# A change to a kernel

A Trainium2 kernel in raw Bass. Each change is traced through the code before it is run; then its result is given, and at the end why.

## The inputs

From the reference program:

~~~python
kernel_name = 'mk_xattn_ffn_d4_seqx_r8_d59ff1'
~~~

The reference program's inputs, by name, type and shape:

~~~text
x: float32 [4, 256, 128]
ctx_1024: float32 [4, 64, 128]
fside_SxS2_0: float32 [256, 64]
mask_BxS_bf1: bool [4, 256]
L0_xattn_Wq: float32 [128, 128]
L0_xattn_Wk: float32 [128, 128]
L0_xattn_Wv: float32 [128, 128]
L0_xattn_Wo: float32 [128, 128]
L0_ffn_Wr: float32 [128, 8]
L0_ffn_W1: float32 [8, 128, 512]
L0_ffn_W2: float32 [8, 512, 128]
L1_xattn_fm_w: float32 [8, 8]
L1_xattn_fm_b: float32 [8]
L1_xattn_fc_w: float32 [128, 256]
L1_xattn_fc_b: float32 [128]
L1_ffn_gate_w: float32 [16, 128]
L1_ffn_Wg: float32 [16, 512, 128]
L1_ffn_Wu: float32 [16, 512, 128]
L1_ffn_Wd: float32 [16, 128, 512]
L1_ffn_Sg: float32 [256, 128]
L1_ffn_Su: float32 [256, 128]
L1_ffn_Sd: float32 [128, 256]
L2_xattn_W_q: float32 [128, 128]
L2_xattn_W_k: float32 [128, 128]
L2_xattn_W_v: float32 [128, 128]
L2_xattn_W_o: float32 [128, 128]
L2_ffn_Wr: float32 [128, 16]
L2_ffn_Wg: float32 [16, 128, 64]
L2_ffn_Wu: float32 [16, 128, 64]
L2_ffn_Wd: float32 [16, 64, 128]
L2_ffn_Sg: float32 [128, 128]
L2_ffn_Su: float32 [128, 128]
L2_ffn_Sd: float32 [128, 128]
L3_xattn_Wq: float32 [16, 128, 64]
L3_xattn_Wk: float32 [16, 128, 64]
L3_xattn_Wv: float32 [16, 128, 64]
L3_xattn_Wo: float32 [1024, 128]
L3_ffn_router_w: float32 [8, 128]
L3_ffn_gate_w: float32 [8, 352, 128]
L3_ffn_up_w: float32 [8, 352, 128]
L3_ffn_down_w: float32 [8, 128, 352]
~~~

## The kernel

This version passes the check below. Parts that the changes do not touch are left out, as marked.

~~~python
import math
from contextlib import ExitStack
import concourse.bass as bass
from concourse import mybir
ALU = mybir.AluOpType
ACT = mybir.ActivationFunctionType
AX = mybir.AxisListType
F32 = mybir.dt.float32
BF16 = mybir.dt.bfloat16
I32 = mybir.dt.int32
U8 = mybir.dt.uint8
P = 128
D = 128
TOK = 1024
T = TOK // P
# ... lines 16 to 36 left out
def build(nc, x_in, ctxT, fside, qmask, aw0, aw1, fmT, fmb, fcb, aw2, aw3,
          wr0, wr1, wr2, wr3, fw0, fw1, fw2, fw3, sh1, sh2, out):
    with ExitStack() as ctx:
# ... lines 40 to 42 left out
        def S(name):
            if name not in sems:
                sems[name] = ctx.enter_context(nc.semaphore(name.replace(" ", "_")))
            return sems[name]
        bank = [ctx.enter_context(nc.psum_tensor(f"bank{i}", [P, 512], F32)) for i in range(8)]
# ... lines 48 to 67 left out
        zero_bf = sb("zero_bf", [P, 512], BF16)
# ... lines 69 to 237 left out
        def _(sp):
            x_t = x_in.rearrange("(t p) d -> p t d", p=P)
            sp.dma_start(x[:, 0:4, :], x_t[:, 0:4, :]).then_inc(S("x_in"), 16)
# ... lines 241 to 280 left out
            for p in range(2):
                sp.wait_ge(S(f"sent{p}"), 2 * 5 * 16)
# ... lines 283 to 302 left out
            for p in range(2):
                sp.wait_ge(S(f"sent{p}"), 160 + 8 * 16)
            xd_odd_t = xd_odd.rearrange("(t p) d -> p t d", p=P)
            for h, landed in enumerate(("x_in", "x_back")):
# ... lines 307 to 318 left out
            sp.wait_ge(S("rows_out"), 16 * T)
# ... lines 320 to 324 left out
        def _(pool):
# ... lines 326 to 340 left out
            def later_constants():
# ... lines 342 to 352 left out
                chain(pool.memset(zero_bf[:, :], 0.0))
# ... lines 354 to 431 left out
            def experts0():
# ... lines 433 to 439 left out
                def scatter(p, k):
                    pool.wait_ge(S("eo"), 5 * p + k + 1)
                    pool.indirect_dma_start(yd, bass.IndirectOffsetOnAxis(to_row[:, 5 * p + k:5 * p + k + 1], 0),
                                            eo0[:, 5 * (p % 2) + k, :], None, bounds_check=2 * TOK - 1, oob_is_err=False
                                            ).then_inc(S(f"sent{p % 2}"), 16)
# ... lines 445 to 450 left out
            def experts1():
# ... lines 452 to 456 left out
                def scatter_add(e):
                    pool.wait_ge(S("eo"), 20 + e + 1)
                    if e >= 2:
                        pool.wait_ge(S(f"sent{e % 2}"), 160 + 16 * (e // 2))
                    pool.indirect_dma_start(xd_odd if e % 2 else xd, bass.IndirectOffsetOnAxis(idx[:, e:e + 1], 0), eo[:, e % 3, :], None,
                                            compute_op=ALU.add).then_inc(S(f"sent{e % 2}"), 16)
# ... lines 463 to 506 left out
            for t in range(T):
                pool.indirect_dma_start(sdram, bass.IndirectOffsetOnAxis(pos[:, t:t + 1], 0), rows[:, t, :], None
                                        ).then_inc(S("rows_out"), 16)
# ... lines 510 to 514 left out
        def _(pe):
# ... lines 516 to 530 left out
                    pe.transpose(bank[2][:, 0:D], aw2_sb[:, 0, :], ident[:, :]).then_inc(S("wqT_mm"), 1)
                    for b in range(B):
                        mm = pe.matmul(bank[1][:, b * D:(b + 1) * D], ctx_dup[:, b].rearrange("p s k -> p (s k)"), aw2_sb[:, 2, :],
                                       start=True, stop=True)
                    mm.then_inc(S("vproj"), 1)
                elif layer == 0:
                    pe.wait_ge(S("aw0_in"), 32)
                    pe.matmul(bank[0][:, 0:BK], aw0_sb[:, 1, :], ctx_sb[:, :], start=True, stop=True).then_inc(S("proj"), 1)
                    keys0(0)
                    pe.wait_ge(S("ctx_in"), 48)
                    for b in range(B):
                        mm = pe.matmul(bank[3][:, b * D:(b + 1) * D], ctx_dup[:, b].rearrange("p s k -> p (s k)"), aw0_sb[:, 2, :],
                                       start=True, stop=True)
                    mm.then_inc(S("vproj"), 1)
                elif layer == 1:
                    pe.wait_ge(S("fm2"), 1)
                    for c in range(2):
                        pe.matmul(bank[c][:, 0:BK], fm2[:, c].rearrange("p h s e -> p (h s e)"), ctx_sb[:, :],
                                  start=True, stop=True).then_inc(S("proj"), 1)
                    for b in range(B):
                        pe.matmul(bank[2 + b][:, 0:256], ctx_dup[:, b].rearrange("p s k -> p (s k)"),
                                  fm2[:, :].rearrange("p c h s e -> p (c h s e)"), start=True, stop=True).then_inc(S("vproj"), 1)
            def values3():
                def proj(c):
                    if c >= 2:
                        pe.wait_ge(S("projT"), c - 1)
                    pe.matmul(bank[c % 2][:, 0:BK], aw3_sb[:, 2, c, :], ctx_sb[:, :], start=True, stop=True).then_inc(S("proj"), 1)
                def out(c):
                    pe.wait_ge(S("kblk"), 4 + c + 1)
                    if c >= 2:
                        pe.wait_ge(S("a_sb"), 6 + c - 1)
                    for b in range(B):
                        mm = pe.matmul(bank[2 + c % 2][:, b * D:(b + 1) * D], kblk[:, c % 2, b * P:(b + 1) * P],
                                       aw3_sb[:, 3, c, :], start=True, stop=True)
                    mm.then_inc(S("kmm"), 1)
                return proj, out
            def values3_first():
                proj, out = values3()
                pe.wait_ge(S("aw3_in"), 16)
                proj(0)
                proj(1)
                out(0)
                proj(2)
            def values3_beside(i):
                proj, out = values3()
                for c in ((), (), (3, 4), (), (), (5, 6), (), (), (7,), ())[i]:
                    proj(c)
                if i not in (2, 5, 8):
                    out((1, 2, None, 3, 4, None, 5, 6, None, 7)[i])
            def keys3():
                def proj(c):
                    if c >= 2:
                        pe.wait_ge(S("projT"), 11 + c - 1)
                    pe.matmul(bank[3 + c % 2][:, 0:BK], aw3_sb[:, 1, c, :], ctx_sb[:, :], start=True, stop=True).then_inc(S("proj"), 1)
                def out(c):
                    q = c // 2
                    if c == 2:
                        pe.wait_ge(S("projT"), 10 + 1)
                    if c % 2 == 0 and q >= 2:
                        pe.wait_ge(S("a_sb"), 14 + 2 * (q - 1))
                    pe.wait_ge(S("projT"), 11 + c + 1)
                    for s in range(2):
                        rows3 = slice(64 * s, 64 * s + 64)
                        mm = pe.matmul(bank[((5, 6), (7, 0))[q % 2][s]][:, (c % 2) * BK:(c % 2 + 1) * BK], aw3_sb[rows3, 0, c, :],
                                       kT3[rows3, c % 4, :], start=True, stop=True)
                        if c % 2:
                            mm.then_inc(S("kmm"), 1)
                proj(0)
                proj(1)
                for c in range(8):
                    out(c)
                    if c + 2 < 8:
                        proj(c + 2)
            def attention(layer):
# ... lines 605 to 610 stand in the diff
                    pe.wait_ge(S("a_sb"), 2)
                    pe.wait_ge(S("kblk"), 4)
                def turn_x(g, j):
                    pe.wait_ge(S("at_lg"), g + 1)
                    pe.wait_ge(S("at_xn"), g + 3)
                    pe.transpose(bank[2 * j][:, 0:P], xa[:, j, :], ident[:, :]).then_inc(S("at_xT"), 1)
                def scores(g, j, b):
                    pe.wait_ge(S("at_xTc"), g + 3)
                    for c in range(2):
                        mm = pe.matmul(bank[2 * j + c][:, :], xaT[:, j, :], A[:, b, 8 * c:8 * c + 8, :].rearrange("p h k -> p (h k)"),
                                       start=True, stop=True)
                    mm.then_inc(S("at_s"), 1)
                def turn(g, j):
                    if layer == 3:
                        pe.wait_ge(S("pnorm"), g - G0 + 1)
                    else:
                        pe.wait_ge(S("at_p"), g + 3)
                    for half in range(2):
                        pe.wait_ge(S("at_ptc"), 2 * g + 3 + half)
                        for q in range(4):
                            c = 4 * half + q
                            mm = pe.transpose(bank[4 + half][:, q * P:(q + 1) * P],
                                              pr[:, j, 2 * c:2 * c + 2, :].rearrange("p h k -> p (h k)"), ident[:, :])
                        mm.then_inc(S("at_pt"), 1)
                def values(g, j, b):
                    pe.wait_ge(S("at_res"), g + 1)
                    for half in range(2):
                        pe.wait_ge(S("at_ptc"), 2 * g + 5 + half)
                        for q in range(4):
                            c = 4 * half + q
                            lhs = PT[:, j, half, q * P:(q + 1) * P]
                            if layer == 3:
                                mm = pe.matmul(bank[6 + j][:, 0:D], lhs, VP3[:, b, c, :], start=(c == 0), stop=(c == PAIRS - 1))
                            else:
                                n = 2 * (nd + 1)
                                mm = pe.matmul(bank[6 + j][:, c * n:(c + 1) * n], lhs,
                                               vview(layer)[:, b, c].rearrange("p s n -> p (s n)"), start=True, stop=True)
                    mm.then_inc(S("at_o"), 1)
                def turn_out(g, j):
                    pe.wait_ge(S("at_on"), g + 3)
                    for c in range(nd // 8):
                        mm = pe.transpose(bank[6 + j][:, c * P:(c + 1) * P], on[:, j, c * P:(c + 1) * P], ident[:, :])
                    mm.then_inc(S("at_ot"), 1)
                def project(g, j):
                    pe.wait_ge(S("at_otc"), g + 3)
                    y = bank[6 + j][:, 256:256 + D]
                    pe.matmul(y, onT[:, j, 0:P], aw0_sb[:, 3, :], start=True, stop=True).then_inc(S("at_y"), 1)
                back = 1 if layer == 3 else 0
                for t in range(-2, T + 1):
                    if layer == 0 and t == -1:
                        keys0(1)
                    if t + 2 < T:
                        turn_x(G0 + t + 2, t % 2)
                    if layer == 0 and t == -1:
                        pe.wait_ge(S("v_sb"), 2)
                    if layer == 0 and t == 0:
                        pe.wait_ge(S("a_sb"), 6)
                    if 0 <= t - back < T:
                        turn(G0 + t - back, (t - back) % 2)
                    if t + 2 < T:
                        scores(G0 + t + 2, t % 2, (t + 2) // 2)
                    if layer != 3 and t >= 1:
                        turn_out(G0 + t - 1, (t - 1) % 2)
                    if 0 <= t - back < T:
                        values(G0 + t - back, (t - back) % 2, (t - back) // 2)
# ... lines 676 to 681 stand in the diff
                def query(b):
                    if b:
                        pe.wait_ge(S("mxT1"), b)
                    for k in range(2):
                        pe.wait_ge(S("xb2"), 2 * b + k + 1)
                        mm = pe.transpose(bank[4][:, k * P:(k + 1) * P], xb1[:, b % 2, k, :], ident[:, :])
                    mm.then_inc(S("xT2_mm"), 1)
                def features(b):
                    pe.wait_ge(S("xbT2"), b + 1)
                    for c in range(2):
                        mm = pe.matmul(bank[5][:, c * 256:(c + 1) * 256], fm2[:, c].rearrange("p h s e -> p (h s e)"), xbT1[:, b % 2, :],
                                       start=True, stop=True)
                    mm.then_inc(S("q2_mm"), 1)
                def row_scores(b):
                    pe.wait_ge(S("qT2"), b + 1)
                    for k in range(2):
                        for c in range(2):
                            if k:
                                pe.wait_ge(S("mx1"), 4 * b + c + 1)
                            pe.matmul(bank[4 + c][:, :], qf1[:, b % 2, c, k * P:(k + 1) * P],
                                      A[:, b, 8 * c:8 * c + 8, :].rearrange("p h k -> p (h k)"), start=True, stop=True).then_inc(S("s1_mm"), 1)
                def turn_max(b):
                    pe.wait_ge(S("mx1"), 4 * b + 4)
                    for k in range(2):
                        mm = pe.transpose(bank[4][:, k * P:(k + 1) * P], mx1[:, k].rearrange("p i g -> p (i g)"), ident[:, :])
                    mm.then_inc(S("mxT1_mm"), 1)
                def scores(b):
                    pe.wait_ge(S("mxT1"), b + 1)
                    for r in range(2):
                        for i in range(4):
                            if r == 0 and b >= 1:
                                pe.wait_ge(S("exp2"), 4 * (b - 1) + i + 1)
                            rows = slice(32 * i, 32 * i + 32)
                            pe.matmul(bank[i][:, r * 256:(r + 1) * 256],
                                      A[rows, b, 8 * r + 2 * i:8 * r + 2 * i + 2, :].rearrange("p h k -> p (h k)"),
                                      qf1[rows, b % 2, r, :], start=True, stop=False)
                        for i in range(4):
                            rows = slice(32 * i, 32 * i + 32)
                            mm = pe.matmul(bank[i][:, r * 256:(r + 1) * 256], less[rows, r].rearrange("p s k -> p (s k)"),
                                           mxT1[rows, b % 2, :], start=False, stop=True)
                            if r == 1:
                                mm.then_inc(S("s2_mm"), 1)
                def values(b):
                    if b >= 1:
                        pe.wait_ge(S("ob2"), b)
                        pe.wait_ge(S("res2"), 2 * b)
                    for dst, den in ((bank[6], False), (bank[7], True)):
                        for c in range(2):
                            for i in range(4):
                                if not den and c == 0:
                                    pe.wait_ge(S("exp2"), 4 * b + i + 1)
                                w = ones1[:, :, :] if den else vb1[:, b, 4 * c + i]
                                mm = pe.matmul(dst[32 * i:32 * i + 32, c * 256:(c + 1) * 256], w.rearrange("p s n -> p (s n)"),
                                               pe2[b % 2][:, i, c * 256:(c + 1) * 256], start=True, stop=True, skip_group_check=True)
                    mm.then_inc(S("o2_mm"), 1)
                def project(b):
                    pe.wait_ge(S("ob2"), b + 1)
                    for k in range(2):
                        y = bank[7][:, k * D:(k + 1) * D]
                        for c in range(2):
                            pe.matmul(y, ob1[b % 2][:, c, k * P:(k + 1) * P], aw1_sb[:, c, :], start=(c == 0), stop=False)
                        mm = pe.matmul(y, ones_row[:, :], fcb_row[:, :], start=False, stop=True)
                    mm.then_inc(S("y2_mm"), 1)
                query(0)
                features(0)
                row_scores(0)
                turn_max(0)
                for b in range(-1, B):
                    if b + 2 < B:
                        query(b + 2)
                    if b + 1 < B:
                        scores(b + 1)
                    if b >= 0:
                        project(b)
                    if b + 2 < B:
                        features(b + 2)
                        row_scores(b + 2)
                    if b + 1 < B:
                        values(b + 1)
                    if b + 2 < B:
                        turn_max(b + 2)
            def attention2():
                pe.wait_ge(S("wqT"), 1)
                keys3()
                def query(b):
                    for k in range(2):
                        pe.wait_ge(S("xb2"), 8 + 2 * b + k + 1)
                        if k == 0 and b >= 1:
                            pe.wait_ge(S("xbT2"), 4 + b)
                        mm = pe.transpose(bank[4][:, k * P:(k + 1) * P], xb2[:, b % 2, k, :], ident[:, :])
                    mm.then_inc(S("xT2_mm"), 1)
                    pe.wait_ge(S("xbT2"), 4 + b + 1)
                    if b >= 1:
                        pe.wait_ge(S("qT2"), 4 + b)
                    pe.matmul(bank[5][:, 0:256], wqT[:, :], xbT2[:, b % 2, :], start=True, stop=True).then_inc(S("q2_mm"), 1)
                def scores(b):
                    pe.wait_ge(S("qT2"), 4 + b + 1)
                    for r in range(2):
                        for i in range(4):
                            if r == 0 and b >= 1:
                                pe.wait_ge(S("exp2"), 16 + 4 * (b - 1) + i + 1)
                            rows = slice(32 * i, 32 * i + 32)
                            mm = pe.matmul(bank[i][:, r * 256:(r + 1) * 256], kb2[rows, b, r, :, :].rearrange("p s k -> p (s k)"),
                                           qT2[rows, b % 2, :], start=True, stop=True)
                            if r == 1:
                                mm.then_inc(S("s2_mm"), 1)
                def values(b):
                    pe.wait_ge(S("clip2"), 2 * b + 2)
                    if b >= 1:
                        pe.wait_ge(S("ob2"), 4 + b)
                    for c0, den in ((0, False), (256, True)):
                        for r in range(2):
                            for j in range(4):
                                w = ones2[:, r, :] if den else vb2[:, b, j, r, :]
                                mm = pe.matmul(bank[6][32 * j:32 * j + 32, c0:c0 + 256], w, pe2[b % 2][:, j, r * 256:(r + 1) * 256],
                                               start=(r == 0), stop=(r == 1), skip_group_check=True)
                    mm.then_inc(S("o2_mm"), 1)
                def project(b):
                    pe.wait_ge(S("ob2"), 4 + b + 1)
                    if b >= 1:
                        pe.wait_ge(S("res2"), 8 + 2 * b)
                    for k in range(2):
                        mm = pe.matmul(bank[7][:, k * D:(k + 1) * D], ob2[:, b % 2, k * P:(k + 1) * P], aw2_sb[:, 3, :],
                                       start=True, stop=True)
# ... lines 806 to 811 stand in the diff
                pe.wait_ge(S("v2"), 4)
                for b in range(B):
                    if b + 1 < B:
                        scores(b + 1)
                    values(b)
                    if b + 2 < B:
                        query(b + 2)
                    project(b)
            def normed(layer):
                for t in range(T):
                    pe.wait_ge(S("f_xn"), T * layer + t + 1)
                    src = rows[:, t, 0:P] if layer == 3 else xn[:, t, :]
                    mm = pe.transpose(bank[t // 4][:, (t % 4) * P:(t % 4 + 1) * P], src, ident[:, :])
                    if t % 4 == 3:
                        mm.then_inc(S("f_xT"), 1)
                pe.wait_ge(S("wr_in"), 64)
                for t in range(T):
                    if t % 4 == 0:
                        pe.wait_ge(S("f_xTc"), 2 * layer + t // 4 + 1)
                    mm = pe.matmul(bank[5 if layer < 3 else 2][:, t * E[layer]:(t + 1) * E[layer]], xnT[:, t * P:(t + 1) * P], wr_sb[layer][:, :],
                                   start=True, stop=True)
                mm.then_inc(S("router"), 1)
            def ranks(flags, n, e):
                pe.matmul(bank[5][:, 0:n], tri_bf[:, :], flags[:, 0:n], start=True, stop=False)
                for k in range(1, T):
                    mm = pe.matmul(bank[5][:, k * e:n], ones_bf[:, :], flags[:, 0:n - k * e], start=False, stop=(k == T - 1))
                return mm
            def search(layer):
                n, e = NP[layer], E[layer]
                for i in range(DIGITS):
                    pe.wait_ge(S("compared"), DIGITS * layer + i + 1)
                    for t in range(T):
                        mm = pe.matmul(bank[4][:, 0:7 * e], ones_bf[:, :], ind[:, t, 0:7 * e], start=(t == 0), stop=(t == T - 1))
                    mm.then_inc(S("counted"), 1)
                    if layer == 0:
                        values3_beside(i)
                    if layer == 1:
                        shared1_beside(i)
                pe.wait_ge(S("tied"), layer + 1)
                for t in range(T):
                    pe.matmul(bank[4][:, 0:e], ones_bf[:, :], above[:, t * e:(t + 1) * e], start=(t == 0), stop=(t == T - 1))
# ... lines 853 to 858 stand in the diff
            def add_out(layer):
                pe.wait_ge(S("f_yT"), 2)
                for t in range(T):
                    mm = pe.transpose(bank[t // 4][:, (t % 4) * P:(t % 4 + 1) * P],
                                      yT[:, t // 4, (t % 4) * P:(t % 4 + 1) * P], ident[:, :])
                    if t % 4 == 3:
                        mm.then_inc(S("f_out"), 1)
            def gated_steps(layer, steps, q0, wg, wu, wd, src, flag):
                ns = len(steps)
                def up(s):
                    m, n, k = steps[s]
                    r = s % 2
                    pe.wait_ge(S(f"h{layer}"), q0 + (s + CREDIT - 1))
                    pe.matmul(bank[2 * r][0:k, :], wg(m), src[:, n * 512:(n + 1) * 512], start=True, stop=True)
                    pe.matmul(bank[2 * r + 1][0:k, :], wu(m), src[:, n * 512:(n + 1) * 512],
                              start=True, stop=True).then_inc(S(f"gu{layer}"), 1)
                def down(s):
                    m, n, k = steps[s]
                    pe.wait_ge(S(f"h{layer}"), q0 + (s + CREDIT + 1))
                    mm = pe.matmul(bank[6 + n][:, :], wd(m)[0:k, :], hh[0:k, s % 2, :], start=False, stop=flag and s >= ns - 1,
                                   skip_group_check=True)
                    mm.then_inc(S(f"down{layer}"), 1)
                return up, down
            def experts0():
                pe.wait_ge(S("large"), 1)
                pe.wait_ge(S("b_p"), 1)
                pe.wait_ge(S("num_t"), 1)
                for g in range(2):
                    for t in range(T):
                        mm = pe.matmul(bank[5][0:96, g * P:(g + 1) * P], large[0][:, t, 4 * g:4 * g + 4, :].rearrange("p e c -> p (e c)"),
                                       b_num[:, t, g].rearrange("p k e c -> p (k e c)"), start=(t == 0), stop=(t == T - 1))
                mm.then_inc(S("tok_mm"), 1)
                pe.wait_ge(S("spread"), 1)
                for g in range(2):
# ... lines 893 to 898 stand in the diff
                    for k in blocks:
                        if k % 3 == 0:
                            pe.wait_ge(S(f"gathered{2 * p + k // 3}"), (3 - k // 3) * 16)
                        mm = pe.transpose(bank[2 + k // 3][:, (k % 3) * P:(k % 3 + 1) * P], xgr0[:, 5 * p + k, 0:D], ident[:, :])
                        if k % 2 == 0 and k:
                            mm.then_inc(S("x_T"), 1)
                def up(s):
                    e, m = divmod(s, 4)
                    if m == 0:
                        pe.wait_ge(S(f"w_in{e % 4}"), 16 * (e // 4 + 1))
                        pe.wait_ge(S("x_Tc"), e + 1)
                    if s >= 2:
                        pe.wait_ge(S("x_h"), s - 1)
                    cols = slice((e % 2) * CAP[0], (e % 2 + 1) * CAP[0])
                    pe.matmul(bank[s % 2][:, 0:CAP[0]], wring[:, e % 4, m * P:(m + 1) * P], xgT0[:, (e // 2) % 2, cols],
                              start=True, stop=True).then_inc(S("x_up"), 1)
                def down(s):
                    e, m = divmod(s, 4)
                    pe.wait_ge(S("x_h"), s + 1)
                    if m == 0 and e >= 2:
                        pe.wait_ge(S("yT0"), e - 1)
                    pe.matmul(bank[6 + e % 2][:, 0:CAP[0]], wring[:, e % 4, 512 + m * P:512 + (m + 1) * P], hh[:, s % 4, 0:CAP[0]],
                              start=(m == 0), stop=(m == 3)).then_inc(S("x_down"), 1)
                def turn_out(e):
                    pe.wait_ge(S("yT0"), e + 1)
                    p, blocks = e // 2, ((0, 1), (2, 3, 4))[e % 2]
                    if p:
                        pe.wait_ge(S("eo"), 5 * (p - 1) + blocks[-1] + 1)
                    for i, k in enumerate(blocks):
                        mm = pe.transpose(bank[4 + e % 2][:, i * P:(i + 1) * P], yT0[:, k * P:(k + 1) * P], ident[:, :])
                    mm.then_inc(S("y0_T"), 1)
                pe.wait_ge(S("a_sb"), 6 + 8)
                turn_in(0, (0, 1, 2))
                for s in range(32):
                    if s == 2:
                        turn_in(0, (3, 4))
                    if s % 8 == 6 and s // 8 + 1 < 4:
                        turn_in(s // 8 + 1, range(5))
                    up(s)
                    if s >= 2:
                        down(s - 2)
                    if s >= 6 and s % 4 == 2:
                        turn_out((s - 6) // 4)
                down(30)
                down(31)
                turn_out(7)
            def experts2():
                open_sums()
                def up(q, wg, wu, u):
                    r, cols = q % 2, slice((q % 2) * 512, (q % 2 + 1) * 512)
                    pe.wait_ge(S("h2"), q + (CREDIT - 1))
                    pe.matmul(bank[2 * r][:, :], wg, xnT[:, cols], start=True, stop=True)
                    if u is not None:
                        pe.matmul(bank[4 + r][:, :], pair_of[:, u, :, :].rearrange("p s m -> p (s m)"), gT3[:, cols],
                                  start=True, stop=True)
                    pe.matmul(bank[2 * r + 1][:, :], wu, xnT[:, cols], start=True, stop=True).then_inc(S("gu2"), 1)
                def down(q, wd):
                    pe.wait_ge(S("h2"), q + (CREDIT + 1))
                    pe.matmul(bank[6 + q % 2][:, :], wd, hh[:, q % 2, :], start=False, stop=False,
                              skip_group_check=True).then_inc(S("down2"), 1)
# ... lines 959 to 964 stand in the diff
                mm.then_inc(S("gates_T"), 1)
                down(0, sh2_sb[:, 2, :])
                down(1, sh2_sb[:, 2, :])
                pe.wait_ge(S("gT3"), 1)
                for q in range(2, 18):
                    u = (q - 2) // 2
                    w = wring[:, u % 2, :]
                    if q % 2 == 0:
                        pe.wait_ge(S(f"w_in{u % 2}"), 16 * (u // 2 + (LOADS[2][u % 2] + 1)))
                    up(q, w[:, 0:P], w[:, P:2 * P], u)
                    if q > 2:
                        down(q - 1, wring[:, ((q - 3) // 2) % 2, 2 * P:3 * P])
                down(17, wring[:, 1, 2 * P:3 * P])
            def experts3():
                n = NP[3]
                pe.wait_ge(S("chosen"), 1)
                for t in range(T):
                    pe.matmul(bank[4][:, 0:8], ones_bf[:, :], oh_bf[:, t * 8:(t + 1) * 8], start=(t == 0), stop=(t == T - 1))
                ranks(oh_bf, n, 8).then_inc(S("places"), 1)
# ... lines 984 to 989 stand in the diff
                        pe.wait_ge(S("x_Tc"), 24 + b - 1)
                    pe.transpose(bank[b % 2][:, 0:P], slots[:, b, 0:P], ident[:, :]).then_inc(S("x_T"), 1)
                def up(b):
                    pe.wait_ge(S("x_Tc"), 24 + b + 1)
                    if b >= 2:
                        pe.wait_ge(S("x_sg"), 16 + b - 1)
                    pe.matmul(bank[2 + b % 2][:, 0:F3_I], x3T[:, b % 2, :], w3[:, bass.ds(base[b], F3_I)], start=True, stop=True)
                    if b >= 2:
                        pe.wait_ge(S("x_h"), 48 + b - 1)
                    pe.matmul(bank[4 + b % 2][:, 0:F3_I], x3T[:, b % 2, :], w3[:, bass.ds(base[b] + F3_I, F3_I)],
                              start=True, stop=True).then_inc(S("x_up"), 1)
                def turn_hidden(b):
                    pe.wait_ge(S("x_h"), 48 + b + 1)
                    if b:
                        pe.wait_ge(S("x_hTc"), 16 + b)
                    for m in range(3):
                        mm = pe.transpose(bank[6][:, m * P:(m + 1) * P], h3[:, b % 2, m * P:(m + 1) * P], ident[:, :])
                    mm.then_inc(S("x_hT"), 1)
                def down(b):
                    pe.wait_ge(S("x_hTc"), 16 + b + 1)
                    if b:
                        pe.wait_ge(S("eo"), 36 + b)
                    for m in range(3):
                        mm = pe.matmul(bank[7][:, 0:D], hT3[:, b % 2, m * P:(m + 1) * P],
                                       w3[:, bass.ds(base[b] + (2 * F3_I + m * P), D)], start=(m == 0), stop=(m == 2))
                    mm.then_inc(S("x_down"), 1)
                turn_in(0)
                up(0)
                turn_in(1)
                for b in range(BLOCKS):
                    turn_hidden(b)
                    if b + 1 < BLOCKS:
                        up(b + 1)
                    if b + 2 < BLOCKS:
                        turn_in(b + 2)
                    down(b)
            def shared1():
                def up(s, which):
                    m, n = s % 2, s // 2
                    if s >= 2:
                        pe.wait_ge(S("sg1") if which == 0 else S("h1"), s - 1)
                    mm = pe.matmul(bank[2 * m + which][:, :], sh1_sb[:, 2 * which + m, :], xnT[:, n * 512:(n + 1) * 512], start=True, stop=True)
                    if which == 1:
                        mm.then_inc(S("gu1"), 1)
                def down(t):
                    pe.wait_ge(S("h1"), 2 * (t // 4) + 2)
                    for m in range(2):
                        mm = pe.matmul(bank[6 + t // 4][:, (t % 4) * P:(t % 4 + 1) * P],
                                       hh[:, 2 * (t // 4) + m, (t % 4) * P:(t % 4 + 1) * P], sh1_sb[:, 4 + m, :],
                                       start=(m == 0), stop=(m == 1), skip_group_check=True)
                    if t % 4 == 3:
                        mm.then_inc(S("down1"), 1)
                return up, down
            def shared1_first():
                up, down = shared1()
                pe.wait_ge(S("sh_in"), 32)
                for s in range(2):
                    up(s, 0)
                    up(s, 1)
            def shared1_beside(i):
                up, down = shared1()
                if i < 4:
                    up(2 + i // 2, i % 2)
                elif i < 8:
                    down(2 * i - 8)
                    down(2 * i - 7)
            def experts1():
                out = bank[5][:, 0:256]
                def ab(v, t):
                    return v[:, t].rearrange("p e c -> p (e c)")
                pe.wait_ge(S("large"), 2)
                pe.wait_ge(S("a_p"), 1)
                for t in range(T):
                    pe.matmul(out, ab(a_num[0], t), ab(large[1], t), start=(t == 0), stop=False)
                pe.wait_ge(S("num_t"), 2)
                for t in range(1, T):
                    mm = pe.matmul(out, ab(a_num[1], t), ab(large[1], t), start=False, stop=(t == T - 1))
                mm.then_inc(S("tok_mm"), 1)
# ... lines 1068 to 1073 stand in the diff
                    pe.transpose(bank[4][:, 0:P], xgr[:, e % 4, 0:D], ident[:, :]).then_inc(S("x_T"), 1)
                def up_x(e):
                    pe.wait_ge(S(f"w_in{e % 4}"), 16 * (LOADS[1][e % 4] + e // 4 + 1))
                    pe.wait_ge(S("x_Tc"), 8 + e + 1)
                    if e >= 2:
                        pe.wait_ge(S("x_sg"), e - 1)
                    pe.matmul(bank[e % 2][:, :], xgT[:, e % 2, :], wring[:, e % 4, 0:512], start=True, stop=True)
                    if e >= 2:
                        pe.wait_ge(S("x_h"), 32 + e - 1)
                    pe.matmul(bank[2 + e % 2][:, :], xgT[:, e % 2, :], wring[:, e % 4, 512:1024], start=True, stop=True
                              ).then_inc(S("x_up"), 1)
                def turn_hidden(e):
                    pe.wait_ge(S("x_h"), 32 + e + 1)
                    if e >= 2:
                        pe.wait_ge(S("x_hTc"), e - 1)
                    for m in range(4):
                        mm = pe.transpose(bank[5 + e % 2][:, m * P:(m + 1) * P], hh[:, e % 2, m * P:(m + 1) * P], ident[:, :])
                    mm.then_inc(S("x_hT"), 1)
                def down_x(e):
                    pe.wait_ge(S("x_hTc"), e + 1)
                    if e:
                        pe.wait_ge(S("eo"), 20 + e)
                    for m in range(4):
                        mm = pe.matmul(bank[7][:, 0:D], hh[:, 2 + e % 2, m * P:(m + 1) * P],
                                       wring[:, e % 4, 1024 + m * P:1024 + (m + 1) * P], start=(m == 0), stop=(m == 3))
                    mm.then_inc(S("x_down"), 1)
                turn_in(0)
                up_x(0)
                turn_in(1)
                for e in range(16):
                    turn_hidden(e)
                    if e + 1 < 16:
                        up_x(e + 1)
                    if e + 2 < 16:
                        turn_in(e + 2)
                    down_x(e)
            def close_sums(layer):
                for c in range(2):
                    mm = pe.matmul(bank[6 + c][:, :], zero_bf[:, 0:P], zero_bf[:, :], start=False, stop=True, skip_group_check=True)
                    mm.then_inc(S("f_sum"), 1)
            pe.wait_ge(S("const"), 1)
            for layer in range(4):
                if layer in attn_layers:
                    prep(layer)
                    attention2() if layer == 2 else attention1() if layer == 1 else attention(layer)
# ... lines 1119 to 1124 stand in the diff
                    if layer == 1:
                        shared1_first()
                    if layer < 2:
                        search(layer)
                    if layer == 0:
                        experts0()
                    elif layer == 1:
                        experts1()
                    elif layer == 2:
                        experts2()
                    else:
                        experts3()
                    if layer == 2:
                        close_sums(2)
                        add_out(2)
        @block.scalar
        def _(act):
            def copy(dst, src):
                return act.activation(dst, src, ACT.Copy)
            def keys0(half, groups):
                for i in groups:
                    act.wait_ge(S("kmm"), 4 * half + i + 1)
                    copy(A[:, 2 * half:2 * half + 2, 4 * i:4 * i + 4, :],
                         bank[4 + i][:, :].rearrange("p (b j k) -> p b j k", b=2, j=4)).then_inc(S("a_sb"), 1)
            def values0():
                act.wait_ge(S("vclear"), 1)
                act.wait_ge(S("vproj"), 1)
                v = vview(0)
                src = bank[3][:, :].rearrange("p (b c s n) -> p b c s n", b=B, c=PAIRS, s=2)
                for s in range(2):
                    copy(v[64 * s:64 * s + 64, :, :, s, 0:ND[0]], src[64 * s:64 * s + 64, :, :, s, :]).then_inc(S("v_sb"), 1)
            def prep(layer):
                nd = ND[layer]
                if layer == 2:
                    act.wait_ge(S("attn_done"), 2)
                    act.wait_ge(S("proj"), 11 + 1)
                    copy(projT[:, 0, :], bank[0][:, 0:BK]).then_inc(S("projT"), 1)
                    act.wait_ge(S("wqT_mm"), 1)
                    copy(wqT[:, :], bank[2][:, 0:D]).then_inc(S("wqT"), 1)
                    keys3()
                    act.wait_ge(S("vclear"), 2 + 1)
                    act.wait_ge(S("vproj"), 5 + 1)
                    src = bank[1][:, :].rearrange("p (b j r s n) -> p b j r s n", b=B, j=4, r=2, s=2)
                    for r in range(2):
                        for half in range(2):
                            rows, c0 = slice(64 * half, 64 * half + 64), 16 * r + 8 * half
                            copy(vb2[rows, :, :, r, c0:c0 + 8], src[rows, :, :, r, half, :]).then_inc(S("v2"), 1)
                elif layer == 0:
                    keys0(0, range(2))
                elif layer == 1:
                    act.wait_ge(S("bias_col"), 1)
                    act.wait_ge(S("attn_done"), 1)
                    for c in range(2):
                        act.wait_ge(S("proj"), 9 + c + 1)
                        act.activation(projT[:, c, :], bank[c][:, 0:BK], ACT.Exp, bias=bias_col[:, 0:1]).then_inc(S("projT"), 1)
                    act.wait_ge(S("vclear"), 1 + 1)
                    act.wait_ge(S("vbias"), B)
                    for b in range(B):
                        src = kblk[:, b // 2, (b % 2) * 512:(b % 2) * 512 + 256].rearrange("p (c s n) -> p c s n", c=PAIRS, s=2)
                        for s in range(2):
                            act.activation(vb1[64 * s:64 * s + 64, b, :, s, :], src[64 * s:64 * s + 64, :, s, :],
                                           ACT.Exp).then_inc(S("v_sb"), 1)
            def values3():
                def proj_out(c):
                    act.wait_ge(S("proj"), 1 + c + 1)
                    if c >= 2:
                        act.wait_ge(S("kblk"), 4 + c - 1)
                    copy(projT[:, c % 2, :], bank[c % 2][:, 0:BK]).then_inc(S("projT"), 1)
                proj_out(0)
                for c in range(8):
                    if c + 1 < 8:
                        proj_out(c + 1)
                    act.wait_ge(S("kmm"), 8 + c + 1)
# ... lines 1198 to 1403 left out
        def _(dve):
# ... lines 1405 to 1432 left out
                dve.tensor_scalar(sgn_i[:, :], chan_i[:, :], 3, 1, ALU.logical_shift_right, ALU.bitwise_and).then_inc(S("dve_step"), 1)
                dve.tensor_scalar(chan_i[:, :], chan_i[:, :], 15, None, ALU.bitwise_and).then_inc(S("dve_step"), 1)
# ... lines 1435 to 1822 left out
            def experts0():
# ... lines 1824 to 1828 left out
                for e in range(8):
# ... lines 1830 to 1836 left out
                    if p >= 2:
                        dve.wait_ge(S(f"sent{p % 2}"), (p // 2) * 5 * 16)
# ... lines 1839 to 1854 left out
            def experts1():
# ... lines 1856 to 1861 left out
                def finish(e):
                    dve.wait_ge(S("x_down"), 32 + e + 1)
                    if e >= 3:
                        dve.wait_ge(S(f"sent{(e - 3) % 2}"), 160 + 16 * ((e - 3) // 2 + 1))
# ... lines 1866 to 1907 left out
            for t in range(T):
                if t % 4 == 0:
                    dve.wait_ge(S("x_back") if t else S("x_in"), 16)
                tile_stats(t)
            for layer in range(4):
                if layer in attn_layers:
                    if layer == 2:
                        keys3()
                        for t in range(T):
                            if t % 4 == 0:
                                dve.wait_ge(S("x_back") if t else S("x_in"), 48)
# ... lines 1919 to 1936 left out
def kernel(**inputs):
# ... lines 1938 to 1953 left out
    arrays = {
        "x_in": g["x"].reshape(1024, 128),
# ... lines 1956 to 1990 left out
~~~

## The check

Each version is built for the chip and then run in the instruction-level simulator with its race detector on. The run must end, and the outputs must be finite and agree with the reference within bounds. A version can fail by a data race, a semaphore race, a deadlock, NaN or inf, wrong values, a read of memory that it has not written, or a refusal by the build. The simulator fills memory that was never written with NaN and refuses most reads of bytes that still belong to an earlier tile.

## Change 1, to the kernel above

~~~diff
--- before.py
+++ after.py
@@ -605,6 +605,7 @@
                 nd = ND[layer]
                 G0 = {0: 0, 3: 8}[layer]
                 if layer == 3:
+                    keep_busy(5, 3)
                     pe.wait_ge(S("a_sb"), 14 + 8)
                     pe.wait_ge(S("a_sb"), 6 + 8)
                 else:
@@ -676,6 +677,9 @@
                     if layer != 3 and t >= 1:
                         project(G0 + t - 1, (t - 1) % 2)
             def attention1():
+                for p in range(2):
+                    pe.wait_ge(S(f"sent{p}"), 160)
+                keep_busy(14, 7)
                 pe.wait_ge(S("kblk"), 12 + 8)
                 pe.wait_ge(S("v_sb"), 2 + 8)
                 pe.wait_ge(S("less"), 1)
@@ -806,6 +810,8 @@
                     mm.then_inc(S("y2_mm"), 1)
                 pe.wait_ge(S("kblk"), 20 + 2)
                 pe.wait_ge(S("a_sb"), 14 + 8)
+                pe.wait_ge(S("x_in"), 48)
+                keep_busy(8, 7)
                 query(0)
                 scores(0)
                 query(1)
@@ -853,6 +859,10 @@
                 ranks(tied, n, e).then_inc(S("tie_ranks"), 1)
                 pe.wait_ge(S("taken"), layer + 1)
                 ranks(taken, n, e).then_inc(S("slot_ranks"), 1)
+                keep_busy(10, 0)
+            def keep_busy(n, free):
+                for _ in range(n):
+                    pe.matmul(bank[free][:, :], zero_bf[:, 0:P], zero_bf[:, :], start=True, stop=True)
             def open_sums():
                 for c in range(2):
                     pe.matmul(bank[6 + c][:, :], zero_bf[:, 0:P], zero_bf[:, :], start=True, stop=False, skip_group_check=True)
@@ -893,6 +903,7 @@
                     mm = pe.matmul(bank[4][:, 10 * g:10 * g + 10], spread0[:, g].rearrange("p a c -> p (a c)"), of_block[:, :],
                                    start=True, stop=True)
                 mm.then_inc(S("idx_mm"), 1)
+                keep_busy(8, 0)
                 def turn_in(p, blocks):
                     if p:
                         pe.wait_ge(S("x_Tc"), 2 * p)
@@ -959,6 +970,7 @@
                 pe.wait_ge(S("sh_in"), 32)
                 up(0, sh2_sb[:, 0, :], sh2_sb[:, 1, :], None)
                 up(1, sh2_sb[:, 0, :], sh2_sb[:, 1, :], None)
+                keep_busy(10, 4)
                 pe.wait_ge(S("gates"), 1)
                 for t in range(T):
                     mm = pe.transpose(bank[4][0:48, :].bitcast(BF16)[:, t * P:(t + 1) * P], gparts[:, t, :], ident_bf[:, :])
@@ -984,6 +996,8 @@
                 pe.wait_ge(S("block_experts"), 1)
                 base = [pe.value_load(eoff[0:1, b:b + 1], min_val=0, max_val=7 * F3_UNIT) for b in range(BLOCKS)]
                 pe.wait_ge(S("w3_in"), 16 * 8)
+                pe.wait_ge(S("rows_out"), 16 * T)
+                keep_busy(12, 6)
                 def turn_in(b):
                     pe.wait_ge(S(f"slots_in{b // 5}"), 16)
                     if b >= 2:
@@ -1068,6 +1082,7 @@
                 pe.wait_ge(S("spread"), 2)
                 pe.matmul(bank[4][:, 0:16], spread[:, :, :].rearrange("p a b -> p (a b)"), hm8[:, :], start=True, stop=True
                           ).then_inc(S("idx_mm"), 1)
+                keep_busy(8, 0)
                 def turn_in(e):
                     pe.wait_ge(S(f"gathered{e % 4}"), 16 * (3 - e % 2) + 16 * (e // 4 + 1))
                     pe.wait_ge(S("x_Tc"), 8 + e)
@@ -1119,6 +1134,7 @@
                 if layer in route_layers():
                     pe.wait_ge(S("banks_free_a"), layer + 1)
                     pe.wait_ge(S("const"), 2)
+                    keep_busy(5, 3)
                     normed(layer)
                     if layer == 0:
                         values3_first()
~~~

### Trace

1. The hunks, in order.
- attention(layer), layer 3: `keep_busy(5, 3)`, writes bank 3 before the `a_sb` waits.
- attention1: waits `sent0`, `sent1` at 160, then `keep_busy(14, 7)`, bank 7.
- attention2: wait `x_in` at 48, then `keep_busy(8, 7)`, bank 7.
- search: `keep_busy(10, 0)` at its end, bank 0; also defines `keep_busy`, a matmul of `zero_bf[:, 0:P]` by `zero_bf` into `bank[free][:, :]`, start and stop both True, no increment.
- experts0: `keep_busy(8, 0)`. experts2: `keep_busy(10, 4)`. experts3: wait `rows_out` at 128, then `keep_busy(12, 6)`. experts1: `keep_busy(8, 0)`. Layer loop: `keep_busy(5, 3)` before `normed`.

2. Is the new matmul legal? The operands are bf16 in SBUF, 128 by 128 and 128 by 512; the output is 512 fp32 columns, one whole bank. `close_sums` issues the same operand pair. The name is a local of the PE function and is looked up when called; every call comes from the layer loop after all the defs. Legal.

3. Is `zero_bf` written before its first read? The writer is `chain(pool.memset(zero_bf[:, :], 0.0))` in `later_constants`. The first new reader is the layer 0 call before `normed`, after `pe.wait_ge(S("const"), 2)`. The increment that makes `const` 2 is left out. Until now the first PE reader was `open_sums` in layer 2, whose only printed constant wait is this same one. Nothing printed contradicts that 2 stands for the later constants; some risk remains here. All other calls come later on the PE.

4. Each call clears and overwrites a whole bank, so the question everywhere is whether a reader of old contents is unfinished, and whether a live or open sum sits there. The Trainium skill's PSUM page says that two engines in one bank and quadrant at once collide, and that matmuls start and complete in program order. So, since the new matmuls use all 128 rows and are not row tiles, PE against PE is safe here, and only ACT and DVE readers matter.

5. Layer loop, bank 3, layer 0. The last bank 3 write is `scores(7, 1, 3)` at t = 5 (j = 1, c = 1). The probabilities are made from what its reader writes; `turn(7, 1)` at t = 7 waits `at_p` at 10, the count offset by a credit of 2, so group 7 is exponentiated. The earlier `vproj` in bank 3 was awaited by `v_sb` at 2. Closed by that `at_p` wait.

6. Same call, other layers. Layer 1: bank 3 holds `scores(3)` with i = 3; `values(3)` waits `exp2` at 4*3+3+1 = 16. Layer 2: `values(3)` waits `clip2` at 8, and clipping follows the exponentials of that batch, by the data. Layer 3: the last `turn(15, 1)` waits `pnorm` at 8, a normalisation of values already exponentiated. In all three, bank 3 has been read.

7. Layer 3 attention, bank 3, before any wait of that function. What was last there? In experts2, `up(17)` has r = 1 and writes bank 3; `down(17)` waits `h2` at 17 + CREDIT + 1, which is `hh` for step 17, a product that consumes bank 3. `add_out(2)` writes banks 0 and 1 only. No printed branch of `prep` is for layer 3. Could the later `scores` be harmed? They start afresh after it on the same engine.

8. attention1, the `sent` waits. In experts0 `scatter(p, k)` runs for p 0 to 3, k 0 to 4, so each of `sent0` and `sent1` gets 10 increments of 16, 160. The wait needs all of them, so no partial fill can pass it. Can the scatters depend on PE work after the wait? They wait `eo` up to 20, fed by transposes that `turn_out(7)` has issued. SP waits the same `2 * 5 * 16`. Later increments are in `scatter_add(e)`, behind `eo` at 20 + e + 1, behind this layer's `x_down`, which the PE issues after the wait. Ordered, no cycle.

9. attention1, bank 7. Its last use in layer 0 is `down` for e = 7 (6 + 7 % 2); `turn_out(7)` waits `yT0` at 8, the copy out of it. `prep(1)` uses banks 0, 1 and 2 to 5. The first bank 7 write of attention1 is its denominators, later in program order. Closes.

10. attention2, bank 7. `keys3` fills banks 7 and 0 for q = 1 and 3; the last is c = 7. The PE has just passed `a_sb` at 14 + 8 = 22, two per q for four q, so q = 3 has been copied out; reuse in `keys3` relies on the same count. `x_in` at 48: the DVE waits the same value in layer 2 before it makes the data of `xb2`, on which `query(0)` waits next. The load hangs on `sent` at 288, all from layer 1. No cycle.

11. End of search, bank 0. Layer 0: `values3_beside` puts proj(6) in bank 0; `out(6)` waits `kblk` at 11, made from `projT` of c = 6, the copy out of bank 0. proj(7) is in bank 1. `normed` contents were awaited by `f_xTc`. Layer 1: `up(2, 0)` writes bank 0 at i = 0; `down(4)` waits `h1` at 4, beyond step 2, whose product needs the gate read from bank 0. The shared sums in banks 6 and 7 are untouched.

12. experts0 and experts1, bank 0 again. Between search and these calls the PE writes banks 4 and 5 only, so nothing new is in bank 0. `up(0)` and `up_x(0)` then overwrite with start=True. `idx_mm` results stand in bank 4, not in bank 0.

13. experts2, bank 4. Are sums open? `open_sums` holds banks 6 and 7; a `start` clears only its own bank. `up(0)` and `up(1)` pass u = None, so bank 4 is not written by them. The last earlier user is `query(3)` in attention2, which waits `xbT2` at 8 itself. Search does not run for layer 2. After the call the bf16 transposes overwrite columns of bank 4, and the reader waits `gates_T`.

14. experts3, bank 6. The last use in layer 3 is attention group 14 (j = 0), local tile 6. `normed(3)` waits `f_xn` at 24 + t + 1 for every t, and tile 6 normalises x with that output added, so bank 6 has been read. Router is bank 2, counts 4, ranks 5. Does `rows_out` at 128 stall the PE? The row scatters need positions from `places`, issued above the wait; SP waits the same 16 * T, and `turn_in(0)` needs the reloaded slots anyway. No cycle seen.

15. Weighing. No operand is illegal, no open sum shares a bank with a call, every added wait names a total already used or needed on the printed path, and each bank was read before a PE wait that precedes the call. The riskiest access is the layer 0 read of `zero_bf` before `normed`, closed by `pe.wait_ge(S("const"), 2)` as far as the printed lines reach; next is bank 3 in layer 3's attention, closed by `down(17)` waiting on `h2`. The forecast is a pass, with doubt from the left-out reader code.

Verdict before the run: it passes the check (chance of passing: 88 in 100).

### Result

The version passed the check. It also gave the right result on a Trainium2 chip.

## Why change 1 passed

A near version failed with a data race:

~~~text
PsumBankConflict: PSUM bank conflict (core 0): DVE READ(bank5) and the earlier PE WRITE(bank5) both use PSUM bank 5, partitions 0-31, and nothing orders them: the earlier instruction is PE instruction #1247 and engine DVE is only synchronized with PE instructions through #1232.
Prior Instruction I-2593 :  PE Matmult out=[dt.float32@bank5_set:[[512, 128], [1, 512]]] in=[dt.bfloat16@zero_bf_set:[[512, 128], [1, 512]], dt.bfloat16@zero_bf_set:[[512, 128], [1, 128]]] start_tensor_calc=True stop_tensor_calc=True tile_size=(128, 128) tile_position=(0, 0) 
[cut]
~~~

From that version to this one:

~~~diff
--- before.py
+++ after.py
@@ -971,5 +971,5 @@
                 up(0, sh2_sb[:, 0, :], sh2_sb[:, 1, :], None)
                 up(1, sh2_sb[:, 0, :], sh2_sb[:, 1, :], None)
-                keep_busy(10, 5)
+                keep_busy(10, 4)
                 pe.wait_ge(S("gates"), 1)
                 for t in range(T):
~~~

The easiest place to break was the filler in `experts2`, which runs while the layer's routing may still be being read. In layer 2 `normed` puts the router logits in `bank[5 if layer < 3 else 2]`, so in bank 5. After `mm.then_inc(S("router"), 1)` the PE goes on through `open_sums()`, `up(0, ...)` and `up(1, ...)` to the filler, and its `pe.wait_ge(S("gates"), 1)` comes only after it. No printed PE wait there shows the DVE done with bank 5.

`keep_busy(10, 4)` keeps clear of that read. Bank 4's last PE use before it is `query(3)`, which itself waits `xbT2` at 4 + 3 + 1 = 8; both `up` calls pass `None` and skip bank 4; `search` does not run for layer 2.

The near version differs in one digit, `keep_busy(10, 5)`. Its message names a DVE read of bank 5 and a PE matmul of `zero_bf` by `zero_bf` there, unordered; the read is likely of the router logits, though the DVE line is not printed. The PSUM page gives the rule: two engines must not use one bank and quadrant at once. The message applies it to partitions 0-31.

The trace in hindsight. The forecast was right. Step 13 decides it: `query(3)` waits `xbT2` at 8 and both `up` calls leave bank 4 alone. It does not mention that bank 5 held router logits whose read no printed PE wait before the filler covers, the likely fault of the near version.

One phrase is false, in step 10: "sent at 288, all from layer 1". Of the 288 on each semaphore, 160 come from `experts0` (10 scatters of 16) and 128 from layer 1's 8 scatter-adds; the no-cycle conclusion stands.

Steps 3, 5, 6, 10 and 14 lean on left-out increments or readers. For this program the pass settles the doubts over `const` at 2, the `at_p` and `pnorm` readers and the added DMA waits in the simulator; the chip run gave the right result.

To carry over. When filler matmuls are added to a PE queue, check for each call which engine last reads the chosen PSUM bank, and that a PE wait before the filler covers that read. A wait placed just after the filler, as for `gates`, does not protect it.
